# A change to a kernel

A Trainium2 kernel in Tile for eight cores. Each change is traced through the code before it is run; then its result is given, and at the end why.

## The inputs

The reference program's inputs, by name, type and shape, before any split over the cores:

~~~text
x: bfloat16 [8, 512, 32, 32]
L0_conv_gn_w: bfloat16 [512]
L0_conv_gn_b: bfloat16 [512]
L0_conv_qkv_w: bfloat16 [1536, 512]
L0_conv_qkv_b: bfloat16 [1536]
L0_conv_proj_w: bfloat16 [512, 512]
L0_conv_proj_b: bfloat16 [512]
L1_conv_gn_w: bfloat16 [512]
L1_conv_gn_b: bfloat16 [512]
L1_conv_wq: bfloat16 [512, 512]
L1_conv_bq: bfloat16 [512]
L1_conv_wk: bfloat16 [512, 512]
L1_conv_bk: bfloat16 [512]
L1_conv_wv: bfloat16 [512, 512]
L1_conv_bv: bfloat16 [512]
L1_conv_wp: bfloat16 [512, 512]
L1_conv_bp: bfloat16 [512]
~~~

## The kernel

This version passes the check below. Parts that the changes do not touch are left out, as marked.

~~~python
import contextlib
import ml_dtypes
import numpy as np
from concourse import mybir
import concourse.bass as bass
from concourse.replica_groups import get_cc_xor_peer_info
from concourse.kernels.custom_comms.mesh import tile_mesh_allgather_device
F32 = mybir.dt.float32
BF16 = mybir.dt.bfloat16
I32 = mybir.dt.int32
I16 = mybir.dt.int16
ALU = mybir.AluOpType
ACTF = mybir.ActivationFunctionType
AX = mybir.AxisListType
EN = mybir.EngineType
G8 = [list(range(8))]
MAGIC = 12582912.0
EPS = 1e-5
R_LO, R_HI = 1e-30, 1e20
BLK = 256
NB = 4
BLOCKS = [256] * 4
SENDS = [(b, (c, c + 1)) for b in range(3) for c in (0, 2)] + [(3, (c,)) for c in range(4)]
UNITS = [(j, n0) for j in range(4) for n0 in range(0, 1024, 256)]
STEPS = [(u, s2) for u in UNITS for s2 in range(4)]
def input_shard_spec():
    c8 = ("core_a", "core_b", "hbm")
    return {
        "x": (c8, None, None, None),
        "L1_conv_wk": (None, c8),
        "L1_conv_wp": (c8, None),
    }
class Consts:
    pass
def setup_consts(tc, pool):
    nc = tc.nc
    K = Consts()
    idn = np.eye(128, dtype=np.float32)
    grp = np.kron(np.eye(8, dtype=np.float32), np.ones((16, 16), dtype=np.float32)) / 16.0
    K.tab = pool.tile([128, 256], F32, name="ctab")
# ... lines 41 to 44 left out
    K.idb = pool.tile([128, 128], BF16, name="idb")
# ... lines 46 to 51 left out
    K.tab2 = pool.tile([128, 134], F32, name="ctab2")
# ... lines 53 to 56 left out
    K.onesb = pool.tile([128, 128], BF16, name="onesb")
    K.onesf = pool.tile([128, 128], F32, name="onesf")
    K.e0 = pool.tile([128, 128], BF16, name="e0")
    K.grph = pool.tile([128, 128], F32, name="grph")
    nc.gpsimd.tensor_scalar(K.grph[:], K.grp, 0.5, None, op0=ALU.mult)
    return K
def fill_consts(tc, K):
    nc = tc.nc
    nc.gpsimd.dma_start(out=K.tab2[:], in_=K.tab2_src[:, :])
    nc.gpsimd.memset(K.onesb[:], 1.0)
    nc.gpsimd.memset(K.onesf[:], 1.0)
    nc.gpsimd.memset(K.e0[:], 0.0)
    nc.gpsimd.memset(K.e0[0:1, :], 1.0)
def gather_stats(tc, sp, st, n, tag):
    allst = sp.tile([128, 8, 2 * n], F32, name=f"allst{tag}")
    tile_mesh_allgather_device(tc, allst[:], st[:], "R p f -> S p R f", replica_groups=G8)
    return allst
def quant_params(tc, K, sp, ps, allst, n, tag):
    nc = tc.nc
    w = 2 * n
    red = sp.tile([128, w], F32, name=f"red{tag}")
    nc.vector.tensor_reduce(red[:], allst[:].rearrange("p r f -> p f r"), axis=AX.X, op=ALU.max)
    pt = ps.tile([128, 512], F32, name="pt", tag="ps")
    nc.tensor.transpose(pt[0:w, 0:128], red[:], K.idf)
    gm = sp.tile([w, 1], F32, name=f"gm{tag}")
    nc.vector.tensor_reduce(gm[:], pt[0:w, 0:128], axis=AX.X, op=ALU.max)
    yield
    pb = ps.tile([128, 512], F32, name="pb", tag="ps")
# ... lines 85 to 89 left out
    scale = sp.tile([128, n], F32, name=f"scale{tag}")
    inv = sp.tile([128, n], F32, name=f"inv{tag}")
    hi = sp.tile([128, n], F32, name=f"hi{tag}")
# ... lines 93 to 95 left out
    zr = sp.tile([128, n], F32, name=f"zr{tag}")
    lo = sp.tile([128, n], F32, name=f"lo{tag}")
# ... lines 98 to 102 left out
def group_affine_fast(tc, K, sp, pg, stats, avg, w, b, tag):
# ... lines 104 to 114 left out
    mean = sp.tile([128, 4], F32, name=f"mean{tag}")
    m2 = sp.tile([128, 4], F32, name=f"m2{tag}")
    var = sp.tile([128, 4], F32, name=f"var{tag}")
    mw = sp.tile([128, 4], F32, name=f"mw{tag}")
    rstd = sp.tile([128, 4], F32, name=f"rstd{tag}")
    sc = sp.tile([128, 4], F32, name=f"gsc{tag}")
    bi = sp.tile([128, 4], F32, name=f"gbi{tag}")
# ... lines 122 to 131 left out
def global_minmax(tc, K, sp, ps, st, n, tag):
    nc = tc.nc
    w = 2 * n
    allst = sp.tile([128, 8, w], F32, name=f"allst{tag}")
    tile_mesh_allgather_device(tc, allst[:], st[:], "R p f -> S p R f", replica_groups=G8)
    red = sp.tile([128, w], F32, name=f"red{tag}")
    nc.vector.tensor_reduce(red[:], allst[:].rearrange("p r f -> p f r"), axis=AX.X, op=ALU.max)
    pt = ps.tile([128, 512], F32, name="pt", tag="ps")
    nc.tensor.transpose(pt[0:w, 0:128], red[:], K.idf)
    gm = sp.tile([w, 1], F32, name=f"gm{tag}")
    nc.vector.tensor_reduce(gm[:], pt[0:w, 0:128], axis=AX.X, op=ALU.max)
    dg = sp.tile([w, w], F32, name=f"dg{tag}")
    nc.vector.tensor_scalar(dg[:], K.idf[0:w, 0:w], gm[:, 0:1], 0.0, op0=ALU.mult, op1=ALU.max)
    pb = ps.tile([128, 512], F32, name="pb", tag="ps")
    nc.tensor.matmul(pb[:, 0:w], lhsT=K.onesf[0:w, :], rhs=dg[:], start=True, stop=True)
    mm = sp.tile([128, w], F32, name=f"mm{tag}")
    nc.vector.tensor_copy(mm[:], pb[:, 0:w])
    scale = sp.tile([128, n], F32, name=f"scale{tag}")
    inv = sp.tile([128, n], F32, name=f"inv{tag}")
    hi = sp.tile([128, n], F32, name=f"hi{tag}")
# ... lines 152 to 154 left out
    zr = sp.tile([128, n], F32, name=f"zr{tag}")
# ... lines 156 to 159 left out
def group_affine(tc, K, sp, ps, mv, w, b, tag):
    nc = tc.nc
    pg = ps.tile([128, 512], F32, name="pg", tag="ps")
    nc.tensor.matmul(pg[:, 0:8], lhsT=K.grp, rhs=mv[:].rearrange("p t s -> p (t s)"), start=True, stop=True)
    gs = sp.tile([128, 4, 2], F32, name=f"gs{tag}")
    nc.vector.tensor_copy(gs[:], pg[:, 0:8].rearrange("p (t s) -> p t s", s=2))
    var = sp.tile([128, 4], F32, name=f"var{tag}")
# ... lines 167 to 169 left out
    rstd = sp.tile([128, 4], F32, name=f"rstd{tag}")
    nc.scalar.activation(rstd[:], var[:], ACTF.Exp, scale=-0.5)
    sc = sp.tile([128, 4], F32, name=f"gsc{tag}")
    bi = sp.tile([128, 4], F32, name=f"gbi{tag}")
# ... lines 174 to 177 left out
def body_safe(tc, ins, outs, K):
    safe = True
    nc = tc.nc
    PX = "s" if safe else "f"
    out = outs[0]
    PSUM = bass.MemoryType.PSUM
    big = tc.tile_pool(name=PX + "persist", bufs=1)
    with big as pp, tc.tile_pool(name=PX + "psc", bufs=2, space=PSUM) as psc, tc.tile_pool(
        name=PX + "ps", bufs=4, space=PSUM
    ) as ps:
        x1 = [pp.tile([128, 1024], F32, name=f"x1_{t}") for t in range(4)]
        fold = pp.tile([128, 8, 8, 64], BF16, name="fold")
        cols = pp.tile([128, 44], F32, name="cols")
        sm = pp
        st2 = pp.tile([128, 4, 2, 2], F32, name="st2")
        rall = pp.tile([128, 64], F32, name="rall")
        with tc.tile_pool(name=PX + "p1", bufs=1) as p1:
            xt = [p1.tile([128, 1024], BF16, name=f"xt{t}") for t in range(4)]
# ... lines 196 to 198 left out
            wn = [p1.tile([128, 4, 512], BF16, name=f"wn{i}") for i in range(3)]
# ... lines 200 to 204 left out
            vec = p1.tile([40, 128], BF16, name="vec")
# ... lines 206 to 223 left out
            vbc = p1.tile([128, 512], BF16, name="vbc")
# ... lines 225 to 228 left out
            pwn = p1.tile([128, 4, 512], BF16, name="pwn")
            nc.sync.dma_start(out=pwn[:], in_=ins["L0_conv_proj_w"].rearrange("(t p) c -> p t c", p=128))
            w1q = p1.tile([128, 4, 512], BF16, name="w1q")
            nc.sync.dma_start(out=w1q[:], in_=ins["L1_conv_wq"].rearrange("(t p) c -> p t c", p=128))
            w1v = p1.tile([128, 4, 512], BF16, name="w1v")
            nc.sync.dma_start(out=w1v[:], in_=ins["L1_conv_wv"].rearrange("(t p) c -> p t c", p=128))
            w1k = p1.tile([128, 4, 64], BF16, name="w1k")
            nc.sync.dma_start(out=w1k[:], in_=ins["L1_conv_wk"].rearrange("(t p) c -> p t c", p=128))
            w1p = p1.tile([64, 512], BF16, name="w1p")
            nc.sync.dma_start(out=w1p[:], in_=ins["L1_conv_wp"][:, :])
            pv = ps.tile([128, 512], BF16, name="pv", tag="ps")
# ... lines 240 to 242 left out
            bvec = p1.tile([128, 8], BF16, name="bvec")
            nc.scalar.copy(bvec[:], pv[:, 28:36])
            mv = sm.tile([128, 4, 2], F32, name="mv")
            for t in range(4):
                bs = p1.tile([128, 2, 6], F32, name=f"bs{t}")
# ... lines 248 to 250 left out
            m2 = sm.tile([128, 4], F32, name="m2")
# ... lines 252 to 254 left out
            h = [p1.tile([128, 1024], BF16, name=f"h{t}") for t in range(4)]
# ... lines 256 to 262 left out
            wT = [p1.tile([128, 4, 512], BF16, name=f"wT{i}") for i in range(3)]
            pT = p1.tile([128, 4, 512], BF16, name="pT")
            def transpose_w(dst, src, k, eng):
                pw = ps.tile([128, 512], BF16, name="pw", tag="ps")
                for j in range(4):
                    nc.tensor.transpose(pw[:, j * 128 : (j + 1) * 128], src[:, j, k * 128 : (k + 1) * 128], K.idb[:])
                if eng == "act":
                    nc.scalar.copy(dst[:, k, :], pw[:])
                else:
                    nc.vector.tensor_copy(dst[:, k, :], pw[:])
# ... lines 273 to 275 left out
            raw = [[p1.tile([128, 1024], BF16, name=f"raw{i}_{j}") for j in range(4)] for i in range(2)]
            st = sm.tile([128, 4], F32, name="stqk")
            for i in range(2):
                mx = p1.tile([128, 1024], BF16, name=f"mx{i}")
                mn = p1.tile([128, 1024], BF16, name=f"mn{i}")
                cb = (cqb, ckb)[i]
                for j in range(4):
                    pq = psc.tile([128, 1024], F32, name="pq", tag="sc")
# ... lines 284 to 306 left out
            escale = sm.tile([128, 1], F32, name="escale")
# ... lines 308 to 312 left out
            vraw = p1.tile([128, 8, 512], BF16, name="vraw")
            vmx = p1.tile([128, 512], BF16, name="vmx")
            vmn = p1.tile([128, 512], BF16, name="vmn")
            for s in range(8):
                pvv = ps.tile([128, 512], F32, name="pvv", tag="ps")
# ... lines 318 to 326 left out
            stv = sm.tile([128, 2], F32, name="stv")
# ... lines 328 to 330 left out
            q = [p1.tile([128, 1024], BF16, name=f"q{j}") for j in range(4)]
            kp = [p1.tile([128, 1024], BF16, name=f"kp{hd}") for hd in range(8)]
# ... lines 333 to 335 left out
            with tc.tile_pool(name=PX + "y", bufs=2) as yp:
                for j in range(4):
                    for i in (1, 0):
                        y = yp.tile([128, 1024], F32, name="y", tag="y")
# ... lines 340 to 346 left out
                va = p1.tile([128, 8, 8, 65], BF16, name="va")
                nc.gpsimd.memset(va[:, :, :, 64:65], 1.0)
                for s2 in range(4):
                    y = yp.tile([128, 1024], F32, name="y", tag="y")
# ... lines 351 to 363 left out
                w1pT = p1.tile([128, 4, 64], BF16, name="w1pT")
                pp_ = ps.tile([128, 512], BF16, name="pp_", tag="ps")
# ... lines 366 to 368 left out
                fmine = p1.tile([128, 8, 64], BF16, name="fmine")
                fbm = p1.tile([1, 2, 64], BF16, name="fbm")
                pf = ps.tile([128, 512], F32, name="pf", tag="ps")
                for kind in range(2):
                    L, R = ((w1q, w1k), (w1v, w1pT))[kind]
# ... lines 374 to 383 left out
                pf2 = ps.tile([128, 512], F32, name="pf2", tag="ps")
                for kind in range(2):
                    R = (w1k, w1pT)[kind]
# ... lines 387 to 398 left out
                fbp = p1.tile([128, 2, 64], BF16, name="fbp")
                fbg = p1.tile([128, 2, 8, 64], BF16, name="fbg")
# ... lines 401 to 405 left out
                pc = ps.tile([128, 512], F32, name="pc", tag="ps")
# ... lines 407 to 415 left out
                fcol = pp.tile([128, 8], F32, name="fcol")
                nc.vector.tensor_copy(fcol[:], pc[:, 0:8])
                nc.vector.tensor_tensor(fcol[:, 4:8], fcol[:, 4:8], cbp, op=ALU.add)
            with tc.tile_pool(name=PX + "att", bufs=2) as ap:
                PT = {}
                av = {}
                def scores_fast(u, s):
                    j, n = divmod(u, 2)
                    if s == 0:
                        PT[u] = ap.tile([128, 8, 2, 512], BF16, name="PT", tag="PT")
                    pq = psc.tile([128, 2, 512], F32, name="pq", tag="sc")
# ... lines 427 to 435 left out
                def scores_safe(u, c):
                    j, n = divmod(u, 2)
                    if c == 0:
                        PT[u] = ap.tile([128, 8, 2, 512], BF16, name="PT", tag="PT")
                    h2, tt = divmod(c, 4)
                    t = n * 4 + tt
                    pq = psc.tile([128, 1024], F32, name="pq", tag="sc")
# ... lines 443 to 451 left out
                def softmax_rows_T(pq, scale_ap, imm, dst):
                    rm = ap.tile([128, 1], F32, name="rm", tag="rm")
# ... lines 454 to 458 left out
                    pr = ap.tile([128, 1024], BF16, name="pr", tag="pr")
                    nc.scalar.activation(pr[:], pq[:], ACTF.Exp, bias=rm[:, 0:1], scale=scale_ap if imm is None else imm)
                    pt = ps.tile([128, 8, 128], BF16, name="ptr", tag="ps")
# ... lines 462 to 464 left out
                def av_chunk(u, c):
# ... lines 466 to 468 left out
                    if tt == 0:
                        av[u, h2] = ps.tile([128, 4, 65], F32, name="av", tag="ps")
# ... lines 471 to 480 left out
                def av_norm(u, h2):
                    if h2 == 0:
                        asb[u] = ap.tile([128, 4, 2, 64], BF16, name="asb", tag="asb")
                    a = av[u, h2]
                    rr = rall[:, (u * 2 + h2) * 4 : (u * 2 + h2) * 4 + 4]
                    nc.vector.reciprocal(rr, a[:, :, 64])
                    nc.vector.tensor_tensor(asb[u][:, :, h2, :], a[:, :, 0:64], rr.unsqueeze(2).broadcast_to([128, 4, 64]), op=ALU.mult)
                def proj_unit(u):
                    j, n = divmod(u, 2)
                    pt = ps.tile([128, 512], BF16, name="pta", tag="ps")
                    for tt in range(4):
                        nc.tensor.transpose(pt[:, tt * 128 : (tt + 1) * 128], asb[u][:, tt].rearrange("p h c -> p (h c)"), K.idb[:])
                    aT = ap.tile([128, 512], BF16, name="aT", tag="aT")
                    nc.vector.tensor_scalar(aT[:], pt[:], sv[:, 0:1], None, op0=ALU.mult)
                    for o in range(4):
                        pj = ps.tile([128, 512], F32, name="pj", tag="ps")
# ... lines 497 to 500 left out
                        else:
                            nc.vector.scalar_tensor_tensor(xs, pj[:], 1.0, xs, op0=ALU.mult, op1=ALU.add, accum_out=st2[:, o, n, 0:1])
                            junk = ap.tile([128, 512], BF16, name="junk", tag="junk")
# ... lines 504 to 519 left out
        mv1 = sm.tile([128, 4, 2], F32, name="mv1")
# ... lines 521 to 523 left out
        with tc.tile_pool(name=PX + "l1", bufs=1) as lp, tc.tile_pool(name=PX + "l1b", bufs=2) as lb:
            recv = [lp.tile([128, 8, 4, BLK], BF16, name=f"recv{b}") for b in range(NB)]
            h1 = [lp.tile([128, 1024], BF16, name=f"h1_{t}") for t in range(4)]
# ... lines 527 to 533 left out
            g = [lp.tile([128, 1024], BF16, name=f"g{t}") for t in range(4)]
            for i in range(4):
                pq = psc.tile([128, 1024], F32, name="pq", tag="sc")
# ... lines 537 to 549 left out
            vp = lp.tile([128, 8, 512], BF16, name="vp")
            for m in range(8):
                pvv = ps.tile([128, 512], F32, name="pvv", tag="ps")
# ... lines 553 to 567 left out
            fl = lp.tile([128, 2 * NB + 2], F32, name="fl")
            def l1_scores(b):
                P1[b] = lb.tile([128, 8, BLK], BF16, name="P1", tag="P1")
                n0 = b * BLK
                if not safe:
                    for mq in range(2):
                        pq = psc.tile([128, 4, BLK], F32, name="pq", tag="sc")
# ... lines 575 to 585 left out
                else:
                    for nt in range(BLK // 128):
                        nn = n0 + nt * 128
                        pq = psc.tile([128, 1024], F32, name="pq", tag="sc")
# ... lines 590 to 598 left out
                        rm = lb.tile([128, 1], F32, name="rm", tag="rm")
                        nc.vector.tensor_reduce(rm[:], pq[:], axis=AX.X, op=ALU.max)
                        nc.vector.tensor_scalar(rm[:], rm[:], -SC1, None, op0=ALU.mult)
                        pr = lb.tile([128, 1024], BF16, name="pr", tag="pr")
                        nc.scalar.activation(pr[:], pq[:], ACTF.Exp, bias=rm[:, 0:1], scale=SC1)
                        pt = ps.tile([128, 8, 128], BF16, name="ptr", tag="ps")
# ... lines 605 to 607 left out
                f4 = lb.tile([128, 4, BLK], BF16, name="f4", tag="f4")
# ... lines 609 to 611 left out
                rinv[b] = (lb.tile([128, BLK], F32, name="rinv", tag="rinv"), f4)
            def l1_out(b):
                n0 = b * BLK
                ri, f4 = rinv[b]
                pz = ps.tile([128, 512], F32, name="pz", tag="ps")
                nc.tensor.matmul(pz[:, 0:BLK], lhsT=K.onesb[:], rhs=f4[:, 0], start=True, stop=True)
                nc.vector.reciprocal(ri[:], pz[:, 0:BLK])
                ot = lb.tile([128, 4, BLK], BF16, name="ot", tag="ot")
                for cc2 in range(2):
                    po = ps.tile([128, 2, BLK], F32, name="po", tag="ps")
# ... lines 622 to 627 left out
                    tmp = lb.tile([128, 2, BLK], F32, name="tmp", tag="tmp")
# ... lines 629 to 644 left out
def body_fast(tc, ins, outs, K):
    nc = tc.nc
    out = outs[0]
    PSUM = bass.MemoryType.PSUM
    with tc.manual_schedule(engines={EN.PE, EN.Activation, EN.DVE}), tc.tile_pool(name="persist", bufs=1) as pp, tc.tile_pool(
        name="psc", bufs=2, space=PSUM
    ) as psc:
        x1 = [pp.tile([128, 1024], F32, name=f"x1_{t}") for t in range(4)]
        fold = pp.tile([128, 8, 8, 64], BF16, name="fold")
        colsG = pp.tile([128, 8], F32, name="colsG")
        colsA = pp.tile([128, 8], F32, name="colsA")
        colsB = pp.tile([128, 24], F32, name="colsB")
        fcol = pp.tile([128, 8], F32, name="fcol")
        st2 = pp.tile([128, 4, 4, 2], F32, name="st2")
        rall = pp.tile([128, 64], F32, name="rall")
# ... lines 660 to 663 left out
        warm = pp.tile([128, 512], BF16, name="warm")
        nc.vector.memset(warm[:], 0.0)
        def warm_pe(n):
            pw = psc.tile([128, 1024], F32, name="pwarm", tag="sc")
            for _ in range(n):
                nc.tensor.matmul(pw[:, 0:512], lhsT=warm[:, 0:128], rhs=warm[:], start=True, stop=True)
        with tc.tile_pool(name="p1", bufs=1) as p1, tc.tile_pool(name="ring", bufs=17) as rp, contextlib.ExitStack() as stack:
            raw = [[p1.tile([128, 1024], BF16, name=f"raw{i}_{j}") for j in range(4)] for i in range(2)]
            vraw = p1.tile([128, 8, 512], BF16, name="vraw")
            q = [p1.tile([128, 1024], BF16, name=f"q{j}") for j in range(4)]
            kp = [p1.tile([128, 1024], BF16, name=f"kp{hd}") for hd in range(4)]
            va = p1.tile([128, 8, 8, 65], BF16, name="va")
            pT = p1.tile([128, 4, 512], BF16, name="pT")
            fmine = p1.tile([128, 8, 64], BF16, name="fmine")
            fbp = p1.tile([128, 2, 64], BF16, name="fbp")
            fbg = p1.tile([128, 2, 8, 64], BF16, name="fbg")
            def quant1(y, src, inv, eng="dve"):
                if eng == "act":
                    nc.scalar.activation(y, src, ACTF.Copy, scale=inv)
                else:
                    nc.vector.tensor_scalar(y, src, inv, None, op0=ALU.mult)
            def quant2(dst, y, lo, hi):
                nc.vector.tensor_scalar(dst, y, hi, lo, op0=ALU.min, op1=ALU.max)
            p0 = stack.enter_context(tc.tile_pool(name="p0", bufs=1))
            ap = stack.enter_context(tc.tile_pool(name="att", bufs=2))
            with tc.tile_pool(name="ps", bufs=4, space=PSUM) as ps:
                xt = [p0.tile([128, 1024], BF16, name=f"xt{t}") for t in range(4)]
# ... lines 691 to 693 left out
                wn = [p0.tile([128, 4, 512], BF16, name=f"wn{i}") for i in range(3)]
                wv_ = ins["L0_conv_qkv_w"].rearrange("(j h t c) k -> t h c j k", h=2, t=3, c=64)
                vecG = p0.tile([8, 128], BF16, name="vecG")
                vecA = p0.tile([8, 128], BF16, name="vecA")
                vecB = p0.tile([24, 128], BF16, name="vecB")
                qb = ins["L0_conv_qkv_b"].rearrange("(j h t c) -> t j h c", h=2, t=3, c=64)
                def load_rows(dst, i, r):
                    d = dst[i * 4 : i * 4 + 4, :]
                    if len(r.shape) == 3:
                        d = d.rearrange("p (h c) -> p h c", h=2)
                    nc.gpsimd.dma_start(out=d, in_=r)
                def row4(name):
                    return ins[name].rearrange("(a b) -> a b", b=128)
# ... lines 707 to 714 left out
                vbc = p0.tile([128, 512], BF16, name="vbc")
# ... lines 716 to 723 left out
                w1q = p0.tile([128, 4, 512], BF16, name="w1q")
                nc.sync.dma_start(out=w1q[:], in_=ins["L1_conv_wq"].rearrange("(t p) c -> p t c", p=128))
                w1k = p0.tile([128, 4, 64], BF16, name="w1k")
                nc.sync.dma_start(out=w1k[:], in_=ins["L1_conv_wk"].rearrange("(t p) c -> p t c", p=128))
                w1p = p0.tile([64, 512], BF16, name="w1p")
                nc.sync.dma_start(out=w1p[:], in_=ins["L1_conv_wp"][:, :])
                w1v = p0.tile([128, 4, 512], BF16, name="w1v")
                nc.sync.dma_start(out=w1v[:], in_=ins["L1_conv_wv"].rearrange("(t p) c -> p t c", p=128))
                pwn = p0.tile([128, 4, 512], BF16, name="pwn")
# ... lines 733 to 735 left out
                wT = [p0.tile([128, 4, 512], BF16, name=f"wT{i}") for i in range(3)]
                def transpose_w_pe(src, k):
                    pw = ps.tile([128, 512], BF16, name="pw", tag="ps")
                    for j in range(4):
                        nc.tensor.transpose(pw[:, j * 128 : (j + 1) * 128], src[:, j, k * 128 : (k + 1) * 128], K.idb[:])
                    return pw
                def transpose_w(dst, src, k):
                    pw = transpose_w_pe(src, k)
                    nc.scalar.copy(dst[:, k, :], pw[:])
                def transpose_vec(vec, n):
                    pv = ps.tile([128, 512], BF16, name="pv", tag="ps")
                    nc.tensor.transpose(pv[:, 0:n], vec[:], K.idb[0:n, 0:n])
                    return pv
                mv = pp.tile([128, 4, 2], F32, name="mv")
                junk = p0.tile([128, 1024], BF16, name="junk0")
                mvh = pp.tile([128, 2], F32, name="mvh")
                for t in (0, 2, 3):
                    bs = p0.tile([128, 2, 6], F32, name=f"bs{t}")
# ... lines 754 to 766 left out
                pg = ps.tile([128, 512], F32, name="pg", tag="ps")
# ... lines 768 to 793 left out
                h = [p0.tile([128, 1024], BF16, name=f"h{t}") for t in range(4)]
# ... lines 795 to 798 left out
                stp = pp.tile([128, 4, 4], F32, name="stp")
                nc.vector.memset(stp[:, 1:4:2, 3:4], 0.0)
                def minmax_tree(mx, mn, w, cx, cn):
                    while w > 256:
                        w //= 2
                        nc.vector.tensor_tensor(mx[:, 0:w], mx[:, 0:w], mx[:, w : 2 * w], op=ALU.max)
                        nc.vector.tensor_tensor(mn[:, 0:w], mn[:, 0:w], mn[:, w : 2 * w], op=ALU.min)
                    nc.vector.tensor_reduce(cx, mx[:, 0:w], axis=AX.X, op=ALU.max)
                    nc.vector.tensor_reduce(cn, mn[:, 0:w], axis=AX.X, op=ALU.min, negate=True)
                def project_qk(i, between):
                    mx = p0.tile([128, 1024], BF16, name="mx", tag="mx")
                    mn = p0.tile([128, 1024], BF16, name="mn", tag="mn")
                    cb = (cqb, ckb)[i]
                    for j in range(4):
                        r = raw[i][j]
                        if i == 0 and j == 3:
                            for n in range(2):
                                sl = slice(n * 512, n * 512 + 512)
                                ph = ps.tile([128, 512], F32, name="ph", tag="ps")
# ... lines 818 to 827 left out
                        pq = psc.tile([128, 1024], F32, name="pq", tag="sc")
# ... lines 829 to 845 left out
                vmx = p0.tile([128, 1024], BF16, name="vmx")
                vmn = p0.tile([128, 1024], BF16, name="vmn")
                vv = vraw[:].rearrange("p (a b) c -> p a (b c)", b=2)
                def q_transposes(j):
                    for k in ((0, 1), (2,), (3,), ())[j]:
                        transpose_w(wT[0], wn[0], k)
# ... lines 852 to 854 left out
                bvec = p0.tile([128, 8], BF16, name="bvec")
# ... lines 856 to 858 left out
                def v_transposes(j):
                    transpose_w(wT[2], wn[2], j)
                    if j == 2:
                        transpose_w(wT[2], wn[2], 3)
                project_qk(0, v_transposes)
                stqk = pp.tile([128, 4], F32, name="stqk")
                nc.vector.tensor_reduce(stqk[:], stp[:], axis=AX.X, op=ALU.max)
                allqk = gather_stats(tc, pp, stqk, 2, "qk")
                w1pT = p0.tile([128, 4, 64], BF16, name="w1pT")
                def v_mm(s, ks):
                    pq, sl = vps[s]
                    for k in ks:
                        nc.tensor.matmul(pq[:, sl], lhsT=h[k][:, s * 128 : (s + 1) * 128], rhs=wT[2][:, k, :], start=k == 0, stop=False)
                def v_bias(s):
                    pq, sl = vps[s]
                    nc.tensor.matmul(pq[:, sl], lhsT=K.e0[:], rhs=vbc[:], start=False, stop=True)
                vps = {}
                def v_alloc(s2):
                    pq = psc.tile([128, 1024], F32, name="pq", tag="sc")
                    for b in range(2):
                        vps[2 * s2 + b] = (pq, slice(b * 512, b * 512 + 512))
                    return pq
# ... lines 881 to 885 left out
                pp_ = ps.tile([128, 512], BF16, name="pp_", tag="ps")
# ... lines 887 to 900 left out
                def quant_ops(j):
                    def y(i):
                        ya[i, j] = p1.tile([128, 1024], I16, name=f"y{i}", tag=f"y{i}")
                        quant1(ya[i, j][:], raw[i][j][:], iqk[:, i : i + 1])
                    def k2(c0=0, c1=1024):
                        quant2(kp[j][:, c0:c1], ya[1, j][:, c0:c1], lqk[:, 1:2], hqk[:, 1:2])
                    def q2(c0=0, c1=1024):
                        quant2(q[j][:, c0:c1], ya[0, j][:, c0:c1], lqk[:, 0:1], hqk[:, 0:1])
                    return y, k2, q2
# ... lines 910 to 915 left out
                escale = pp.tile([128, 1], F32, name="escale")
                nc.vector.scalar_tensor_tensor(escale[:], sqk[:, 0:1], 0.125, sqk[:, 1:2], op0=ALU.mult, op1=ALU.mult)
                PT = {}
                def scores(i):
                    (j, n0), s2 = STEPS[i]
                    pq = psc.tile([128, 2, 2, 256], F32, name="pq", tag="sc")
                    for b in range(2):
                        s = 2 * s2 + b
                        for h2 in range(2):
                            hs = slice(h2 * 64, h2 * 64 + 64)
                            nc.tensor.matmul(
                                pq[:, h2, b, :],
                                lhsT=kp[j][hs, s * 128 : (s + 1) * 128],
                                rhs=q[j][hs, n0 : n0 + 256],
                                start=True,
                                stop=True,
                            )
                    PT[i] = rp.tile([128, 2, 2, 256], BF16, name="PT", tag="PT")
                    nc.scalar.activation(PT[i][:], pq[:], ACTF.Exp, scale=ereg)
# ... lines 935 to 942 left out
                vmx2 = p0.tile([128, 512], BF16, name="vmx2")
                vmn2 = p0.tile([128, 512], BF16, name="vmn2")
                nc.vector.tensor_tensor(vmx[:], vv[:, 0], vv[:, 1], op=ALU.max)
                nc.vector.tensor_tensor(vmn[:], vv[:, 0], vv[:, 1], op=ALU.min)
                scores(0)
                nc.vector.tensor_tensor(vmx2[:], vraw[:, 4], vraw[:, 5], op=ALU.max)
                nc.vector.tensor_tensor(vmn2[:], vraw[:, 4], vraw[:, 5], op=ALU.min)
                for b in range(2):
                    ph = ps.tile([128, 512], F32, name="ph", tag="ps")
# ... lines 952 to 956 left out
                    nc.vector.tensor_tensor(vmx2[:], vmx2[:], vmx[:, b * 512 : b * 512 + 512], op=ALU.max)
                    nc.vector.tensor_tensor(vmn2[:], vmn2[:], vmn[:, b * 512 : b * 512 + 512], op=ALU.min)
                    nc.vector.tensor_tensor(vmx2[:], vmx2[:], vraw[:, 6 + b], op=ALU.max)
                    nc.vector.tensor_tensor(vmn2[:], vmn2[:], vraw[:, 6 + b], op=ALU.min)
                vmx, vmn = vmx2, vmn2
                stv = pp.tile([128, 2], F32, name="stv")
                minmax_tree(vmx, vmn, 512, stv[:, 0:1], stv[:, 1:2])
                allv = gather_stats(tc, pp, stv, 1, "v")
                q2(256)
            with tc.tile_pool(name="pav", bufs=2, space=PSUM) as pav, tc.tile_pool(name="pm", bufs=2, space=PSUM) as pm:
# ... lines 967 to 969 left out
                def av_step(i):
                    (j, n0), s2 = STEPS[i]
                    u = i // 4
                    if s2 == 0:
                        av[u] = pav.tile([128, 512], F32, name="av", tag="av")[:, 0:260].rearrange("p (m c) -> p m c", c=65)
                    for b in range(2):
                        for h2 in range(2):
                            for tt in range(2):
                                nc.tensor.matmul(
                                    av[u][:, tt * 2 + h2, :],
                                    lhsT=PT[i][:, h2, b, tt * 128 : (tt + 1) * 128],
                                    rhs=va[:, 2 * s2 + b, 2 * j + h2, :],
                                    start=s2 == 0 and b == 0 and tt == 0 and h2 == 0,
                                    stop=s2 == 3 and b == 1,
                                    skip_group_check=True,
                                )
                    if s2 == 3:
                        asb[u] = ap.tile([128, 4, 64], BF16, name="asb", tag="asb")
# ... lines 988 to 992 left out
                def proj_t(u):
                    pt = pm.tile([128, 512], BF16, name="pta", tag="pm")
                    for tt in range(2):
                        nc.tensor.transpose(
                            pt[:, tt * 128 : (tt + 1) * 128], asb[u][:, 2 * tt : 2 * tt + 2].rearrange("p h c -> p (h c)"), K.idb[:]
                        )
                    aT[u] = ap.tile([128, 256], BF16, name="aT", tag="aT")
                    if u >= 14:
                        nc.scalar.activation(aT[u][:], pt[:, 0:256], ACTF.Copy, scale=sv[:, 0:1])
                    else:
                        nc.vector.tensor_scalar(aT[u][:], pt[:, 0:256], sv[:, 0:1], None, op0=ALU.mult)
                def proj_o(u, o):
                    j, n0 = UNITS[u]
                    pj = pm.tile([128, 512], F32, name="pj", tag="pm")
                    nc.tensor.matmul(pj[:, 0:256], lhsT=pT[:, j, o * 128 : (o + 1) * 128], rhs=aT[u][:], start=True, stop=True)
                    xs = x1[o][:, n0 : n0 + 256]
                    if j < 3:
                        nc.vector.tensor_tensor(xs, pj[:, 0:256], xs, op=ALU.add)
                    else:
                        nc.vector.scalar_tensor_tensor(xs, pj[:, 0:256], 1.0, xs, op0=ALU.mult, op1=ALU.add, accum_out=st2[:, u - 12, o, 0:1])
                def squares(u, o, eng):
                    j, n0 = UNITS[u]
                    jk = ap.tile([128, 256], BF16, name="junk", tag=f"junk{eng}")
                    xs = x1[o][:, n0 : n0 + 256]
                    if eng == "act":
                        nc.scalar.activation(jk[:], xs, ACTF.Square, accum_out=st2[:, u - 12, o, 1:2])
                    else:
                        nc.vector.scalar_tensor_tensor(jk[:], xs, 1.0, xs, op0=ALU.mult, op1=ALU.mult, accum_out=st2[:, u - 12, o, 1:2])
                def v_quant():
                    yv = {}
                    def first(s2):
                        yv[s2] = ap.tile([128, 1024], I16, name="yv", tag="yv")
                        quant1(yv[s2][:], vv[:, s2], iv[:, 0:1])
                    def second(s2):
                        quant2(
                            va[:, 2 * s2 : 2 * s2 + 2, :, 0:64].rearrange("p a h c -> p (a h) c"),
                            yv[s2][:].rearrange("p (g c) -> p g c", c=64),
                            lv[:, 0:1],
                            hv[:, 0:1],
                        )
                    return first, second
                pfs = {}
                def fold_part(kind, c):
                    L, R = ((w1q, w1k), (w1v, w1pT))[kind]
                    if c == 0 and kind == 0:
                        pfs[0] = pm.tile([128, 512], F32, name="pf", tag="pm")
                    pf = pfs[0]
                    for d in range(4):
                        nc.tensor.matmul(
                            pf[:, (kind * 4 + c) * 64 : (kind * 4 + c + 1) * 64],
                            lhsT=L[:, d, c * 128 : (c + 1) * 128],
                            rhs=R[:, d, :],
                            start=d == 0,
                            stop=d == 3,
                        )
                def fold_bias():
                    pf2 = pm.tile([128, 512], F32, name="pf2", tag="pm")
                    for kind in range(2):
                        R = (w1k, w1pT)[kind]
# ... lines 1052 to 1060 left out
                def fold_send(pf2):
                    nc.vector.tensor_copy(fmine[:].rearrange("p a b -> p (a b)"), pfs[0][:])
                    nc.vector.tensor_copy(fbp[0:1].rearrange("p a b -> p (a b)"), pf2[0:1, 0:128])
                    tile_mesh_allgather_device(tc, fold[:], fmine[:], "R p k f -> S p k R f", replica_groups=G8)
                    tile_mesh_allgather_device(tc, fbg[:], fbp[:], "R p k f -> S p k R f", replica_groups=G8)
                def fold_cols():
                    pc = pm.tile([128, 512], F32, name="pc", tag="pm")
                    for kind in range(2):
                        for c in range(4):
                            nc.tensor.matmul(
                                pc[:, kind * 4 + c : kind * 4 + c + 1],
                                lhsT=fbg[0:1, kind, 2 * c : 2 * c + 2, :].rearrange("p r f -> p (r f)"),
                                rhs=K.onesb[0:1, 0:1],
                                start=True,
                                stop=True,
                            )
                    nc.vector.tensor_copy(fcol[:], pc[:, 0:8])
                    nc.vector.tensor_tensor(fcol[:, 4:8], fcol[:, 4:8], cbp, op=ALU.add)
                class TagPool:
                    def tile(self, *a, **k):
                        k["tag"] = "av"
                        return pav.tile(*a, **k)
                def proj_w_transpose(k):
                    pw = pm.tile([128, 512], BF16, name="pw", tag="pm")
                    for j in range(4):
                        nc.tensor.transpose(pw[:, j * 128 : (j + 1) * 128], pwn[:, j, k * 128 : (k + 1) * 128], K.idb[:])
                    nc.vector.tensor_copy(pT[:, k, :], pw[:])
                qv = quant_params(tc, K, pp, TagPool(), allv, 1, "v")
                N = len(STEPS)
                LAG = 16
                QV0 = 5
                AV0 = 7
                nav = 0
                pend = []
                sq = []
                def one_av(i):
                    nonlocal nav
                    av_step(nav)
                    nav += 1
                    if nav % 4 == 0:
                        pend.append((i + 1, nav // 4 - 1, None))
                def piece(i):
                    if not pend or pend[0][0] > i:
                        return 0
                    _, u, o = pend.pop(0)
                    if o is None:
                        proj_t(u)
                        pend.extend((i + 2, u, k) for k in range(4))
                    else:
                        proj_o(u, o)
                        if u >= 12:
                            sq.append((i + 2, u, o))
                    return 1
                def burst(i):
                    t = 0.0
                    for k in range(3):
                        t += 0.131 * piece(i)
                        if nav < min(N, i - 1, max(0, 2 * (i - AV0))) and t < 0.7:
                            one_av(i)
                            t += 0.267
                for i in range(N):
                    while nav <= i - LAG:
                        one_av(i)
                    if i > 2:
                        scores(i)
                    if i == QV0 + 1:
                        sv, iv = next(qv)
                        vq1, vq2 = v_quant()
                        vq1(0)
                        vq1(1)
                        lv, hv = next(qv)
                        for s2 in range(4):
                            vq2(s2)
                            if s2 < 2:
                                vq1(s2 + 2)
                    if i == QV0:
                        next(qv)
                    if i in (3, 4):
# ... lines 1139 to 1146 left out
                    for j, i0 in ((1, 10), (2, 24), (3, 40)):
                        if i0 <= i < i0 + 5:
                            y, k2, q2 = quant_ops(j)
                            (lambda: y(1), lambda: y(0), lambda: k2(0, 512), lambda: k2(512), q2)[i - i0]()
                    if i == 35:
                        fold_cols()
                    if i % 2 == 1:
                        burst(i)
                    if sq and sq[0][0] <= i:
                        squares(*sq.pop(0)[1:], "dve")
                        if sq and sq[0][0] <= i:
                            squares(*sq.pop(0)[1:], "dve")
                while nav < N:
                    one_av(N)
                for _, u, o in sq:
                    squares(u, o, "act")
                warm_pe(1)
                rest = []
                for _, u, o in pend:
                    if o is None:
                        proj_t(u)
                        warm_pe(1)
                        rest += [(u, k) for k in range(4)]
                    else:
                        rest.append((u, o))
                pg = pav.tile([128, 512], F32, name="pg", tag="av")
# ... lines 1173 to 1175 left out
                for u, o in rest:
                    proj_o(u, o)
                    warm_pe(1)
                for u, o in rest:
                    squares(u, o, "act")
                warm_pe(2)
                next(ga)
# ... lines 1183 to 1186 left out
        with tc.tile_pool(name="l1", bufs=1) as lp, tc.tile_pool(name="l1b", bufs=2) as lb, tc.tile_pool(
            name="ps1", bufs=4, space=PSUM
        ) as ps:
            NB = len(BLOCKS)
            starts = [sum(BLOCKS[:b]) for b in range(NB)]
            recv = [lp.tile([128, 8, len(cts), BLOCKS[b]], BF16, name=f"recv{i}") for i, (b, cts) in enumerate(SENDS)]
            h1 = [lp.tile([128, 1024], BF16, name=f"h1_{t}") for t in range(4)]
            for n in range(2):
                sl = slice(n * 512, n * 512 + 512)
                for t in range(4):
                    if t == 3 or (n == 1 and t == 2):
                        nc.scalar.activation(h1[t][:, sl], x1[t][:, sl], ACTF.Identity, bias=gbi1[:, t : t + 1], scale=gsc1[:, t : t + 1])
                    else:
                        nc.vector.tensor_scalar(h1[t][:, sl], x1[t][:, sl], gsc1[:, t : t + 1], gbi1[:, t : t + 1], op0=ALU.mult, op1=ALU.add)
            for t in range(4):
                nc.gpsimd.tensor_scalar(x1[t][:], x1[t][:], fcol[:, 4 + t : 5 + t], None, op0=ALU.add)
            g = [lp.tile([128, 1024], BF16, name=f"g{t}") for t in range(4)]
            for i0 in (0, 2):
                pgq = {i: psc.tile([128, 1024], F32, name="pq", tag="sc") for i in (i0, i0 + 1)}
# ... lines 1206 to 1220 left out
            vp = lp.tile([128, 8, 512], BF16, name="vp")
            def l1_v(m):
                pvv = ps.tile([128, 512], F32, name="pvv", tag="ps")
# ... lines 1224 to 1238 left out
            fl = lp.tile([128, 2 * NB], F32, name="fl")
            MB = max(BLOCKS)
            def l1_scores(b, sums=True):
                w = BLOCKS[b]
                n0 = starts[b]
                P1[b] = lb.tile([128, 8, MB], BF16, name="P1", tag="P1")
                per = min(1024 // w, 8)
                for mq in range(8 // per):
                    pq = psc.tile([128, 1024], F32, name="pq", tag="sc")
# ... lines 1248 to 1261 left out
                f4 = lb.tile([128, 4, MB], BF16, name="f4", tag="f4")
# ... lines 1263 to 1266 left out
            def l1_norm(b):
                w = BLOCKS[b]
                pz = ps.tile([128, 512], F32, name="pz", tag="ps")
                nc.tensor.matmul(pz[:, 0:w], lhsT=K.onesb[:], rhs=F4[b][:, 0, 0:w], start=True, stop=True)
                ri = lb.tile([128, MB], F32, name="rinv", tag="rinv")
                nc.scalar.activation(ri[:, 0:w], pz[:, 0:w], ACTF.Ln)
                nc.scalar.activation(ri[:, 0:w], ri[:, 0:w], ACTF.Exp, scale=-1.0)
                RI[b] = ri
            RI = {}
            PO = {}
            def l1_mm(b, cc2):
                w = BLOCKS[b]
                po = PO[b, cc2] = ps.tile([128, 2, 256], F32, name="po", tag="ps")
                for c, ct in enumerate(cc2):
                    for m in range(8):
                        nc.tensor.matmul(
                            po[:, c, 0:w], lhsT=vp[:, m, ct * 128 : (ct + 1) * 128], rhs=P1[b][:, m, 0:w], start=m == 0, stop=m == 7
                        )
            def l1_evac(b, cc2):
                w = BLOCKS[b]
                n0 = starts[b]
                nn = len(cc2)
                po = PO[b, cc2]
                ri = RI[b]
                ot = lb.tile([128, nn, w], BF16, name="ot", tag=f"ot{nn}", bufs=3)
                tmp = lb.tile([128, 2, MB], F32, name="tmp", tag="tmp")
                nc.vector.tensor_tensor(tmp[:, 0:nn, 0:w], po[:, 0:nn, 0:w], ri[:, 0:w].unsqueeze(1).broadcast_to([128, nn, w]), op=ALU.mult)
                for c, ct in enumerate(cc2):
                    nc.vector.tensor_tensor(ot[:, c, :], tmp[:, c, 0:w], x1[ct][:, n0 : n0 + w], op=ALU.add)
                return ot
            orr = out.rearrange("b c h w -> b c (h w)").rearrange("b (t p) n -> p b t n", p=128)
            gall = lp.tile([128, 8, 1], F32, name="gall")
            with tc.collective(replica_groups=G8, shared_outs=[r[:] for r in recv] + [gall[:]], sems=len(SENDS) + 1) as cc:
# ... lines 1300 to 1326 left out
                def out_part(i):
                    b, cts = SENDS[i]
                    l1_mm(b, cts)
                    if b not in RI:
                        l1_norm(b)
                    send(i, l1_evac(b, cts))
                def window(b):
                    w = BLOCKS[b]
                    nc.vector.tensor_reduce(fl[:, 2 * b : 2 * b + 1], RI[b][:, 0:w], axis=AX.X, op=ALU.max)
                    nc.vector.tensor_reduce(fl[:, 2 * b + 1 : 2 * b + 2], RI[b][:, 0:w], axis=AX.X, op=ALU.min)
# ... lines 1337 to 1355 left out
                mm_ = lp.tile([128, 4], F32, name="mm_")
# ... lines 1357 to 1359 left out
                good = lp.tile([128, 1], F32, name="good")
                nc.vector.scalar_tensor_tensor(good[:], mm_[:, 1:2], R_LO, mm_[:, 0:1], op0=ALU.is_ge, op1=ALU.mult)
                P = P1[3]
                w = BLOCKS[3]
                f2 = lb.tile([128, 2, MB], BF16, name="f2", tag="f4")
                nc.vector.tensor_tensor(f2[:], P[:, 0:2], P[:, 2:4], op=ALU.add)
                nc.vector.tensor_tensor(f2[:, 0], f2[:, 0], f2[:, 1], op=ALU.add)
                def last_mm(ct, ms):
                    for m in ms:
                        nc.tensor.matmul(
                            PO[3, (ct,)][:, 0, 0:w],
                            lhsT=vp[:, m, ct * 128 : (ct + 1) * 128],
                            rhs=P[:, m, 0:w],
                            start=m == 0,
                            stop=m == 7,
                        )
                for ct in range(4):
                    PO[3, (ct,)] = ps.tile([128, 2, 256], F32, name="po", tag="ps")
                    last_mm(ct, range(4))
                pz = psc.tile([128, 1024], F32, name="pz", tag="sc")
# ... lines 1380 to 1384 left out
                RI[3] = lb.tile([128, MB], F32, name="rinv", tag="rinv")
# ... lines 1386 to 1397 left out
            pfl = ps.tile([128, 512], F32, name="pfl", tag="ps")
            nc.tensor.matmul(pfl[0:1, 0:8], lhsT=K.onesf[:, 0:1], rhs=gall[:].rearrange("p r f -> p (r f)"), start=True, stop=True)
            fsum = lp.tile([1, 1], F32, name="fsum")
            nc.vector.tensor_reduce(fsum[:], pfl[0:1, 0:8], axis=AX.X, op=ALU.add)
            flag = pp.tile([1, 1], I32, name="flag")
# ... lines 1403 to 1405 left out
def kernel(tc, ins, outs):
    with tc.tile_pool(name="consts", bufs=1) as cp:
        K = setup_consts(tc, cp)
        bad = body_fast(tc, ins, outs, K)
        with tc.If(bad == 1, preferred_fallthrough_block=False):
            body_safe(tc, ins, outs, K)
~~~

## The check

Each version is built for the chip and then run in the instruction-level simulator with its race detector on. The run must end, and the outputs must be finite and agree with the reference within bounds. A version can fail by a data race, a semaphore race, a deadlock, NaN or inf, wrong values, a read of memory that it has not written, or a refusal by the build. The simulator fills memory that was never written with NaN and refuses most reads of bytes that still belong to an earlier tile. Tile gives a tile its slot at its first write; tiles of one tag take their slots in the order in which the code first writes them, while other ready work may be reordered; a deadlock over slots is found when the kernel is built. The race detector takes semaphore waits and drains, with what follows from them, as order. Queue order serves between TensorE's matmuls and transposes, except in the row-tile case below; on another engine it does not order a compute instruction's write after an earlier compute instruction's read, whatever the distance. It also counts as data races, when nothing orders them, two engines on one PSUM bank and 32-partition quadrant, reads included; two matmuls from different row tiles of one tiling mode into one bank and quadrant; and two Pool instructions in which different Q7 cores both read or both write the same 16 partitions, the cores being counted from each operand's start partition. A wait on an engine's compute instruction covers its earlier compute instructions. Most reads of SBUF or PSUM bytes last written under another tensor's name are refused, padding included.

## Change 1, to the kernel above

~~~diff
--- before.py
+++ after.py
@@ -956,13 +956,14 @@
                     scores(1 + b)
                     nc.vector.tensor_tensor(vmx2[:], vmx2[:], vmx[:, b * 512 : b * 512 + 512], op=ALU.max)
                     nc.vector.tensor_tensor(vmn2[:], vmn2[:], vmn[:, b * 512 : b * 512 + 512], op=ALU.min)
+                    if b == 1:
+                        q2(256)
                     nc.vector.tensor_tensor(vmx2[:], vmx2[:], vraw[:, 6 + b], op=ALU.max)
                     nc.vector.tensor_tensor(vmn2[:], vmn2[:], vraw[:, 6 + b], op=ALU.min)
                 vmx, vmn = vmx2, vmn2
                 stv = pp.tile([128, 2], F32, name="stv")
                 minmax_tree(vmx, vmn, 512, stv[:, 0:1], stv[:, 1:2])
                 allv = gather_stats(tc, pp, stv, 1, "v")
-                q2(256)
             with tc.tile_pool(name="pav", bufs=2, space=PSUM) as pav, tc.tile_pool(name="pm", bufs=2, space=PSUM) as pm:
                 av = {}
                 asb = {}
@@ -1112,12 +1113,10 @@
                             sq.append((i + 2, u, o))
                     return 1
                 def burst(i):
-                    t = 0.0
                     for k in range(3):
-                        t += 0.131 * piece(i)
-                        if nav < min(N, i - 1, max(0, 2 * (i - AV0))) and t < 0.7:
+                        if k < (3 if nav < i - 6 else 2) and nav < min(N, i - 1, i - AV0 if i < AV0 + 4 else N):
                             one_av(i)
-                            t += 0.267
+                        piece(i)
                 for i in range(N):
                     while nav <= i - LAG:
                         one_av(i)
@@ -1127,14 +1126,17 @@
                         sv, iv = next(qv)
                         vq1, vq2 = v_quant()
                         vq1(0)
-                        vq1(1)
                         lv, hv = next(qv)
                         for s2 in range(4):
                             vq2(s2)
-                            if s2 < 2:
-                                vq1(s2 + 2)
+                            if s2 < 3:
+                                vq1(s2 + 1)
                     if i == QV0:
                         next(qv)
+                    if 5 <= i <= 8:
+                        dummy = pm.tile([128, 512], F32, name="dummy", tag="pm")
+                        for _ in range(2):
+                            nc.tensor.matmul(dummy[:], lhsT=warm[:, 0:128], rhs=warm[:], start=True, stop=True)
                     if i in (3, 4):
                         for c in range((i - 3) * 4, (i - 2) * 4):
                             fold_part(c // 4, c % 4)
~~~

### Trace

1. The hunks in order.
   - Hunk 1 moves `q2(256)` into the `b == 1` trip. It touches `q[0][:, 256:1024]`, `ya[0, 0]`, `lqk` and `hqk` on DVE.
   - Hunk 2 rewrites `burst`. It changes how many `one_av` calls each odd `i` makes and puts `one_av` before `piece`. It touches tags `av`, `asb`, `aT`, `pm`, `PT` and the lists `pend`, `sq`.
   - Hunk 3 reorders `vq1`/`vq2` (tag `yv`, two slots, and `va`).
   - Hunk 4 adds `dummy` tiles, tag `pm`, at `i` = 5 to 8, with two matmuls each from `warm`.

2. Hunk 1: does any score read `q[0]` columns 256 and up before the moved write, or is `y` of `j = 0` missing? `scores(0)` to `scores(3)` have `n0 = 0` and read columns 0 to 255. Column 256 is first needed by `scores(4)` in the later loop. The call is now earlier on DVE, and `q2` only uses limits and `ya[0, 0]`. The writes of `ya` and the calls on columns 0 to 255 fall in lines left out, but `scores(0)` precedes the new place and already needs quantised `q`. `vmx2` and `vmn2` are not touched by `q2`. This closes.

3. Hunk 3: the new DVE sequence is vq1(0), `next(qv)`, vq2(0), vq1(1), vq2(1), vq1(2), vq2(2), vq1(3), vq2(3). Each `yv[s2]` is written before it is read, and at most one is live against two slots. `iv` comes from the first `next`, `lv, hv` from the second. All four quarters of `va` are still issued at `i == 6`, and the first `one_av` is later (step 5). This closes.

4. Hunk 4: is `dummy` legal, and can it starve `pm`? `[128, 512]` F32 is 2 KiB per partition, one bank, which is the limit the Trainium skill gives for one matmul output. `warm` is set by `nc.vector.memset(warm[:], 0.0)` before the loop. Nothing reads `dummy`, so its slot frees when its own matmuls end. `pf` holds one of the two slots from `i = 3` until `fold_send`. The places of `fold_bias`, `fold_send` and `proj_w_transpose` are left out, so whether both slots are held at some `dummy` cannot be settled. No fault is shown by the printed lines.

5. Hunk 2, first trips. `AV0 = 7`, and `burst` runs at odd `i`.
   - i=7: the limit is min(64, 6, 0) = 0, so nothing runs.
   - i=9: the limit is 2, so nav goes 0 to 2.
   - i=11: the limit is min(64, 10, 64) = 10 and `i - 6` is 5. Three trips take nav to 5, and nav = 4 appends `(12, 0, None)`.
   - i=13: nav starts at 5 < 7, goes to 7, and k = 2 fails `7 < 7` and then `2 < 2`. `piece` runs `proj_t(0)`.
   - i=15: nav goes from 7 to 9.

   From there nav after odd `i` is `i - 6`. Every consumed index is at most `i - 2`, so its `PT` exists. Live `PT` tiles are about ten against the ring's 17. This part closes.

6. Middle trips: does `piece` keep up? Unit u is finished by `one_av` at i = 4u + 11. `proj_t(u)` runs at 4u + 13, `proj_o(u, 0..2)` at 4u + 15, and `proj_o(u, 3)` at 4u + 17, in the burst that also runs `proj_t(u + 1)`. The `asb` pair is never oversubscribed here, and `aT[u]` has its last read before `proj_t(u + 1)` in the same burst. The steady state closes.

7. Last trips. At i=61 nav reaches 55, and the pieces are `proj_o(11, 3)` and `proj_t(12)`. At i=63 nav reaches 57: passing 56 appends `(64, 13, None)`, and the pieces are `proj_o(12, 0)`, `(12, 1)`, `(12, 2)`. The loop ends there. `while nav < N: one_av(N)` now runs seven times and appends units 14 and 15. So `pend` holds `(63, 12, 3)`, `(64, 13, None)`, `(65, 14, None)`, `(65, 15, None)`. In the passing code nav was held by `i - 1`, which is 62 at the end; unit 14 was finished at i=61 and `proj_t(14)` ran at i=63, so only unit 15 was left to transpose in the tail.

8. Is the tail's `asb[15]` stuck? `asb` has two slots, holding 13 and 14 when the DVE work of unit 15 writes. It must wait for the transposes of `proj_t(13)`. On PE those follow the last `av_step` and `warm_pe(1)`, and need a `pm` slot last read by the DVE adds of i=63, which sit earlier on DVE. So PE reaches `proj_t(13)`, `asb[13]` is released, and DVE goes on. This does not close a cycle.

9. Now `aT`, with tag `aT` in a pool of `bufs=2`. The tail loop takes `pend` in order: `(12, 3)` only goes into `rest`, then `proj_t(13)`, `proj_t(14)`, `proj_t(15)` run. Every `proj_o` comes afterwards, in `for u, o in rest:`.
   - `aT[12]` is still live, because `proj_o(12, 3)` has not run.
   - `aT[13]` takes the slot of `aT[11]`, free since i=61. It is written on DVE and frees the `pm` slot of `pt` 13.
   - `aT[14]` is written by `nc.scalar.activation(aT[u][:], pt[:, 0:256], ...)`. Both slots hold 12 and 13, so it waits for `aT[12]`, whose last reader is the matmul of `proj_o(12, 3)`.
   - `pt` 15 takes the `pm` slot of `pt` 13. `aT[15]` waits behind `aT[14]`.

10. Can `proj_o(12, 3)` run and release it? It needs `pj = pm.tile([128, 512], F32, name="pj", tag="pm")`. The two `pm` slots hold `pt` 14 and `pt` 15. `pt` 14 is released only after the activation that writes `aT[14]`, and `pt` 15 only after the one that writes `aT[15]`. The first waits for `aT[12]`, which this very matmul must release; the second waits for a later slot still. The ring is `pj(12,3)` → `pt` 14 → `aT[14]` → `aT[12]` → `proj_o(12, 3)`.

11. Could another order escape? Tiles of one tag are first written in code order, so no `pj` precedes `pt` 14 or 15, and `aT[14]` cannot move ahead. PE, ACT and DVE are also under `tc.manual_schedule`. `pg` and `pwarm` are in other pools and free no `pm` slot. The left-out lines 1173 to 1175 come after the three `proj_t` calls and cannot read `aT[12]` for `proj_o(12, 3)`. The passing code avoided the ring since only two units, 14 and 15, still had `aT` live in its tail.

12. Weighing: hunks 1 and 3 close, and hunk 4 shows no fault in printed lines. The slower `burst` leaves units 12 to 15 for a tail that holds two `aT` and two `pm` slots, and the cycle of step 10 follows on every schedule. The forecast is a deadlock over slots, found when the kernel is built.

Verdict before the run: it deadlocks (chance of passing: 4 in 100).

### Result

The version deadlocked.

~~~text
concourse.bass_interp.DeadlockException: Deadlock detected!
Tile aT_2050 (needed by I-2051, InstActivation from kernel.py::1002) is waiting for a slot of tag 'aT' (without tag= or offset=, a tile's tag is its name) of pool 'att' (bufs=2); all of that tag's slots are held by aT_1924, aT_2043.
Tile pj_2062 (needed by I-2063, InstMatmult from kernel.py::1008) is waiting for a slot of tag 'pm' of pool 'pm' (bufs=2); all of that tag's slots are held by pta_2047, pta_2054.
If the tiles on a line above must be live at the same time, raise bufs= for their tag or give some of them another tag.
Core 0, ins I-2058, InstActivation from kernel.py::1002 deadlocked waiting for instruction I-2051, InstActivation from kernel.py::1002 to start in instruction I-2058
Core 0, ins I-2064, InstTensorScalarPtr from kernel.py::1013 deadlocked waiting for instruction I-2063, InstMatmult from kernel.py::1008 to complete in instruction I-2064
Core 0, ins I-2066, InstMatmult from kernel.py::669 deadlocked waiting for instruction I-2063, InstMatmult from kernel.py::1008 to start in instruction I-2066
Core 0, ins I-2068, InstMatmult from kernel.py::1008 deadlocked waiting for instruction I-2063, InstMatmult from kernel.py::1008 to start in instruction I-2068
Core 0, ins I-2068, InstMatmult from kernel.py::1008 deadlocked waiting for instruction I-2066, InstMatmult from kernel.py::669 to start in instruction I-2068
Core 0, ins I-2069, InstTensorScalarPtr from kernel.py::1013 deadlocked waiting for instruction I-2068, InstMatmult from kernel.py::1008 to complete in instruction I-2069
Core 0, ins I-2069, InstTensorScalarPtr from kernel.py::1013 deadlocked waiting for instruction I-2064, InstTensorScalarPtr from kernel.py::1013 to start in instruction I-2069
Core 0, ins I-2071, InstMatmult from kernel.py::669 deadlocked waiting for instruction I-2068, InstMatmult from kernel.py::1008 to start in instruction I-2071
Core 0, ins I-2071, InstMatmult from kernel.py::669 deadlocke
~~~

## Trying a fix

Steps 9 and 10 found it. `aT_2050` is `aT[14]`, refused by `aT_1924` and `aT_2043` (12 and 13); `pj_2062` is the tile of `proj_o(12, 3)`, refused by `pta_2047` and `pta_2054`. The repair must issue the projections of units 12 and 13 before `proj_t(14)`.

~~~diff
--- before.py
+++ after.py
@@ -1165,11 +1165,20 @@
                 warm_pe(1)
                 rest = []
+                early = []
                 for _, u, o in pend:
                     if o is None:
                         proj_t(u)
                         warm_pe(1)
-                        rest += [(u, k) for k in range(4)]
+                        new = [(u, k) for k in range(4)]
                     else:
-                        rest.append((u, o))
+                        new = [(u, o)]
+                    if u < 14:
+                        for v, k in new:
+                            proj_o(v, k)
+                        early += new
+                    else:
+                        rest += new
+                for u, o in early:
+                    squares(u, o, "act")
                 pg = pav.tile([128, 512], F32, name="pg", tag="av")
                 ga = group_affine_fast(
~~~

`proj_o(12, 3)` and the four of unit 13 now release both `aT` slots before units 14 and 15 need them. The `asb[15]` write still waits for `proj_t(13)`, whose `pm` slot is freed by an add of i=63, ahead of it on DVE. No space is added. Squares of 12 and 13 precede `pg`, in case left-out lines likely read their sums. A fault hidden behind the deadlock remains the main risk. Chance of passing: 87 in 100.

The patched version passed the check.

The run confirms that the ring is gone and that no second fault shows in the check; the patched version was not run on a chip. The patch cures the fault, with more order than needed: "units 12 and 13 before `proj_t(14)`" is false. It is enough that `proj_o(12, 3)` comes before `proj_t(15)`: its `pj` can then take the `pm` slot of `pt` 13, and its matmul releases `aT[12]` for `aT[14]`. It gives up queueing unit 13's projections behind later transposes. Putting its squares before `pg` rests on a guess at left-out lines.

## Why change 1 failed

The deciding rule is that a tag has `bufs` slots, and that tiles of one tag are first written in code order. The order comes from the check's text; the message names the slot counts, two each for `aT` and `pm`.

Before the change, `aT` of unit 12 was already released when the tail began, so `aT[14]` could be written and give its `pm` slot to the next `pj`. That let unit 13's projections run and free the slot for `aT[15]`.

On a chip. The build stops while the instructions are being ordered, so no program exists and nothing reaches a chip.

The trace in hindsight. The forecast was right, and steps 9 and 10 decided it: the tiles they place in the slots are those in the message.

Step 7 is false in "`proj_t(14)` ran at i=63, so only unit 15 was left to transpose in the tail". Recounted, the passing code's burst at 63 runs `proj_o(12, 3)`, `(13, 0)` and `(13, 1)`, so its tail has `(13, 2)`, `(13, 3)` and the transposes of 14 and 15.

Step 11 is false in "only two units, 14 and 15, still had `aT` live in its tail": unit 13's was live too.

Step 4 left the `dummy` tiles open on unseen lines; the patched version keeps them and passes, though no run tested that hunk alone.

To carry over. When a change shifts how much pipelined work is left for a drain loop, list the pending items at loop exit and walk the drain with the slot counts of every tag. Check whether a consumer that must release one tag is issued behind producers that fill the tag it needs.
